# A change to a kernel

A Trainium2 kernel in raw Bass. Each change is traced through the code before it is run; then its result is given, and at the end why.

## The inputs

The reference program's inputs, by name, type and shape:

~~~text
x: float32 [16, 112, 256]
ctx_1024: float32 [16, 375, 256]
mask_Bx1xSxS2_ff1: float32 [16, 1, 112, 375]
g_xattn: float32 [2]
g_ffn: float32 [2]
L0_xattn_Wq: float32 [256, 1024]
L0_xattn_Wk: float32 [256, 1024]
L0_xattn_Wv: float32 [256, 1024]
L0_xattn_Wo: float32 [1024, 256]
L0_xattn_bo: float32 [256]
L0_ffn_w_gate: float32 [768, 256]
L0_ffn_w_up: float32 [768, 256]
L0_ffn_w_down: float32 [256, 768]
L1_xattn_wq_w: float32 [256, 256]
L1_xattn_wq_b: float32 [256]
L1_xattn_wk_w: float32 [256, 256]
L1_xattn_wk_b: float32 [256]
L1_xattn_wv_w: float32 [256, 256]
L1_xattn_wv_b: float32 [256]
L1_xattn_wo_w: float32 [256, 256]
L1_xattn_wo_b: float32 [256]
L1_ffn_norm_weight: float32 [256]
L1_ffn_router_w: float32 [8, 256]
L1_ffn_sw1: float32 [256, 1024]
L1_ffn_sb1: float32 [1024]
L1_ffn_sw2: float32 [1024, 256]
L1_ffn_sb2: float32 [256]
L1_ffn_ew1: float32 [8, 256, 1024]
L1_ffn_eb1: float32 [8, 1024]
L1_ffn_ew2: float32 [8, 1024, 256]
L1_ffn_eb2: float32 [8, 256]
~~~

## The kernel

This version passes the check below. Parts that the changes do not touch are left out, as marked.

~~~python
import concourse.bass as bass
from concourse import mybir
from contextlib import ExitStack
F32 = mybir.dt.float32
# ... lines 5 to 10 stand in the diff
B, S, D, NC = 16, 112, 256, 375
T = B * S
KD = D // 128
NKV, KV = 3, 125
H = 16
DH0, DH1 = 64, 16
IN0 = H * DH0
CK0 = IN0 // 128
FF0 = 768
OC0 = FF0 // 128
FF1 = 1024
HC1 = FF1 // 128
E = 8
MAXT = (2 * T + E * 127) // 128
ROW = D + 1 + E
PACK = 7
NPACK = (MAXT + PACK - 1) // PACK
W1N, W2N = KD * FF1, HC1 * D
WN = W1N + W2N
CH, LB = 1024, 3
QBLK = 32
TG = 4
NG = B // TG
GW = TG * S
NP = H // 2
WS = 32.0
# ... lines 37 to 42 stand in the diff
class Chain:
    def __init__(self, eng, sem):
        self.eng, self.sem, self.n = eng, sem, 0
    def __call__(self, instruction):
        self.n += 1
        instruction.then_inc(self.sem, 1)
        self.eng.wait_ge(self.sem, self.n)
def make_allocators(nc, ctx):
    def sb(name, shape, dt=F32):
        return ctx.enter_context(nc.sbuf_tensor(name, shape, dt))
    def ps(name, shape, dt=F32):
        return ctx.enter_context(nc.psum_tensor(name, shape, dt))
    def sem(name):
        return ctx.enter_context(nc.semaphore(name))
    return sb, ps, sem
def clear_semaphores(nc):
    used = sorted(nc.released_uncleared_semaphores)
    with nc.Block() as block:
        @block.gpsimd
        def _(pool):
            nc.gpsimd.sem_clear(range(used[0], used[-1] + 1))
def setup_phase(nc, A, x_res, ident32, ident16, gates, x_in, g_in):
    with ExitStack() as ctx:
        sb, ps, sem = make_allocators(nc, ctx)
        zeroed, made = sem("id_zeroed"), sem("id_made")
        block = ctx.enter_context(nc.Block())
        @block.sync
        def _(sp):
            sp.dma_start(x_res[:], A["x"].rearrange("(t p) d -> p t d", p=S)).then_inc(x_in, 16)
            for i, name in enumerate(("g_xattn", "g_ffn")):
# ... lines 73 to 81 left out
def norm_phase(nc, tag, x_res, ident32, xh, xl, n_out=None, rms_w=None, quant=None, weights=((), 0), start=None,
               quantiser=None):
    with ExitStack() as ctx:
        sb, ps, sem = make_allocators(nc, ctx)
# ... lines 86 to 93 left out
        amax, inv = sb(f"{tag}_amax", [128, 2]), sb(f"{tag}_inv", [128, 1])
        tp = ps(f"{tag}_tp", [128, 4, 512])
        loads, stage_cols = weights
        SB = 3
        stage = sb(f"{tag}_stage", [128, SB, stage_cols]) if loads else None
        arrived = [sem(f"{tag}_w_in{i}") for i in range(SB)]
        scaled, w_hi, w_lo, rms_in, tanh_done = (sem(f"{tag}_{n}") for n in (
            "scaled", "w_hi", "w_lo", "rms_in", "tanh_done"))
        chain, var_ready, std_ready = sem(f"{tag}_chain"), sem(f"{tag}_var_ready"), sem(f"{tag}_std_ready")
        xn_ready, transposed, hi_done, lo_done = (sem(f"{tag}_{n}") for n in
                                                  ("xn_ready", "transposed", "hi_done", "lo_done"))
        amax_part, amax_all = sem(f"{tag}_amax_part"), sem(f"{tag}_amax_all")
        norms = 1 if rms_w is None else 2
        if quantiser is not None:
            quantiser.allocate(sb, ps, sem)
        block = ctx.enter_context(nc.Block())
        @block.sync
        def _(sp):
# ... lines 112 to 115 left out
            for i, (src, hi, lo) in enumerate(loads):
                wait(sp, w_lo, i - (SB - 1))
                sp.dma_start(stage[:, i % SB, 0:hi.free_size()].rearrange("p (a b) -> p a b", a=src.shape[1]),
                             src).then_inc(arrived[i % SB], 16)
        @block.vector
        def _(dve):
            link = Chain(dve, chain)
            def statistics(src, epsilon, ms):
                for t in range(B):
                    last = nc.vector.bn_stats(stats[:, t, :], src[:, t, :])
# ... lines 126 to 147 left out
            statistics(x_res, 1e-5, False)
            for t in range(B):
                last = nc.vector.tensor_scalar(xn[:, t, :], x_res[:, t, :], mv[:, t, 0:1], rstd[:, t:t + 1],
                                               ALU.subtract, ALU.mult)
# ... lines 152 to 160 left out
            if quant is not None:
                link(last)
                nc.vector.tensor_reduce(amax[0:S, 0:1], xn[:], AX.XY, ALU.max,
                                        apply_absolute_value=True).then_inc(amax_part, 1)
# ... lines 165 to 169 left out
                nc.vector.tensor_scalar(xn[:], xn[:], -MAGIC, None, ALU.add).then_inc(xn_ready, B)
            for j in range(NG * KD):
                g, k = j // KD, j % KD
                dve.wait_ge(hi_done, j + 1)
                nc.vector.tensor_tensor(xl[:, k, g * GW:(g + 1) * GW], tp[:, j % 4, 0:GW],
                                        xh[:, k, g * GW:(g + 1) * GW], ALU.subtract).then_inc(lo_done, 1)
# ... lines 176 to 178 left out
        def _(pool):
            for i, (src, hi, lo) in enumerate(loads):
                pool.wait_ge(w_hi, i + 1)
                nc.gpsimd.tensor_tensor(lo, stage[:, i % SB, 0:hi.free_size()], hi, ALU.subtract).then_inc(w_lo, 1)
            if quant is not None:
                quantiser.divide(pool)
                pool.wait_ge(amax_part, 1)
                nc.gpsimd.partition_all_reduce(amax[:, 1:2], amax[:, 0:1], 128,
                                               bass.bass_isa.ReduceOp.max).then_inc(amax_all, 1)
                quantiser.multiply(pool)
        @block.scalar
        def _(act):
            def split(i):
                src, hi, lo = loads[i]
                st = stage[:, i % SB, 0:hi.free_size()]
                act.wait_ge(arrived[i % SB], 16 * (i // SB + 1))
                nc.scalar.activation(st, st, ACT.Copy, scale=WS).then_inc(scaled, 1)
                act.wait_ge(scaled, i + 1)
                nc.scalar.activation(hi, st, ACT.Copy).then_inc(w_hi, 1)
# ... lines 198 to 207 left out
            if start is not None:
                _, g_in, gates, tanh_g = start
                act.wait_ge(g_in, 32)
                nc.scalar.activation(tanh_g[:], gates[:], ACT.Tanh).then_inc(tanh_done, 1)
            for j in range(NG * KD):
                g, k = j // KD, j % KD
                act.wait_ge(transposed, j + 1)
                nc.scalar.activation(xh[:, k, g * GW:(g + 1) * GW], tp[:, j % 4, 0:GW],
                                     ACT.Copy).then_inc(hi_done, 1)
# ... lines 217 to 219 left out
        def _(pe):
            for j in range(NG * KD):
                g, k = j // KD, j % KD
                pe.wait_ge(xn_ready, TG * (g + 1))
# ... lines 224 to 233 left out
def products(nc, out, pairs):
    n = len(pairs)
    for i, (wh, wl, mh, ml) in enumerate(pairs):
        nc.tensor.matmul(out, wh, mh, start=(i == 0), stop=False)
        nc.tensor.matmul(out, wh, ml, start=False, stop=False)
        last = nc.tensor.matmul(out, wl, mh, start=False, stop=(i == n - 1))
    return last
def attention0_phase(nc, A, x_res, xh, xl, ident32, tanh_g, ctx16, start):
    SC = float(DH0) ** -0.5 / (WS * WS)
    PW = 384
    with ExitStack() as ctx:
        sb, ps, sem = make_allocators(nc, ctx)
# ... lines 246 to 256 left out
        gate = sb("a0_gate", [S, 1])
# ... lines 258 to 276 left out
        (ctx_in, bo_in, zeroed, ctx_hi, ctx_lo, scored, max_ready, exp_done,
         p_transposed, pt_hi, pt_lo, pv_done, job_done, job_hi, job_lo,
         o_ready, chain, bo_scaled, bo_added, ctx_kept) = (sem(f"a0_{n}") for n in names)
# ... lines 280 to 287 left out
        G = B * NP
# ... lines 289 to 314 left out
        def _(pe):
            def project(name, b, bank):
# ... lines 317 to 342 left out
                last.then_inc(job_done, 1)
            def job(name, b):
                i = NUMBER[name, b]
                wait(pe, job_lo, i - 1)
                if name == "K0":
                    pe.wait_ge(ctx_lo, b + 1)
                if name == "OT0":
                    pe.wait_ge(o_ready, 2 * b + 1)
                if name == "OT1":
                    pe.wait_ge(o_ready, 2 * b + 2)
                if name == "W":
                    pe.wait_ge(job_lo, NUMBER["OT1", b] + 1)
                project(name, b, i % 2)
            def scores(g):
# ... lines 357 to 360 left out
                for n, (q, k) in enumerate(((qh, kh), (qh, kl), (ql, kh))):
                    for i in range(2):
                        r = slice(64 * i, 64 * i + 64)
                        mm = nc.tensor.matmul(ps_s[:, i, 0:NC], q[r, c, p, :], k[r, c, p, :],
                                              start=(n == 0), stop=(n == 2))
                        if n == 2:
                            mm.then_inc(scored, 1)
            def transposes(g):
                for i in range(2):
                    pe.wait_ge(exp_done, 2 * g + i + 1)
                    wait(pe, pt_lo, 2 * (g - 1) + i + 1)
                    for t in range(NKV):
                        mm = nc.tensor.transpose(ps_t[:, i, t * S:(t + 1) * S],
                                                 p32[:, g % 2, i, t * KV:t * KV + 128], ident32[0:S, 0:S])
                    mm.then_inc(p_transposed, 1)
# ... lines 376 to 407 left out
        def _(act):
            def high(name, b):
                i = NUMBER[name, b]
                bank, c = i % 2, b % 2
                act.wait_ge(job_done, i + 1)
# ... lines 413 to 425 left out
            def exponentials(g):
                for i in range(2):
                    act.wait_ge(max_ready, 2 * g + i + 1)
                    h = 2 * (g % NP) + i
                    nc.scalar.activation(p32[:, g % 2, i, 0:NC], ps_s[0:S, i, 0:NC], ACT.Exp,
                                         bias=nb[:, g % 2, i:i + 1], scale=SC,
                                         accum_out=rsum[:, h:h + 1]).then_inc(exp_done, 1)
            def transposed_high(g):
                for i in range(2):
                    act.wait_ge(p_transposed, 2 * g + i + 1)
                    wait(act, pv_done, 2 * (g - 2) + i + 1)
                    nc.scalar.activation(pt[:, g % 2, i, 0, :, 0:S], ps_t[0:KV, i, 0:NKV * S].rearrange(
                        "p (t s) -> p t s", t=NKV), ACT.Copy).then_inc(pt_hi, 1)
            act.wait_ge(ctx_in, 16)
            nc.scalar.activation(cx[:, 0, 0, :, :], ctx32[:], ACT.Copy).then_inc(ctx_hi, 1)
# ... lines 441 to 443 left out
            for g in range(SLOTS):
                js = [j for j in slot_jobs(g) if j[0] != "W"]
                if 0 <= g - 1 < G:
# ... lines 447 to 449 left out
                if g < G:
# ... lines 451 to 454 left out
        def _(pool):
# ... lines 456 to 458 left out
            for b in range(B):
                nc.gpsimd.tensor_tensor(x_res[:, b, :], x_res[:, b, :], bo_g[:], ALU.add).then_inc(bo_added, 1)
            for b in range(1, B):
                c = b % 2
                pool.wait_ge(ctx_in, 16 * b + 16)
                if b >= 2:
                    pool.wait_ge(job_done, NUMBER["V12", b - 2] + 1)
                    pool.wait_ge(job_done, NUMBER["K7", b - 2] + 1)
# ... lines 467 to 469 left out
                nc.gpsimd.tensor_tensor(cx[:, c, 1, :, :], ctx32[:], cx[:, c, 0, :, :], ALU.subtract).then_inc(ctx_lo, 1)
        @block.vector
        def _(dve):
            link = Chain(dve, chain)
            def low(name, b):
                i = NUMBER[name, b]
                bank, c = i % 2, b % 2
                if name == "W":
                    dve.wait_ge(job_done, i + 1)
                    nc.vector.scalar_tensor_tensor(out=x_res[:, b, :], in0=ps_j[0:S, bank, 0:D], scalar=gate[:],
                                                   in1=x_res[:, b, :], op0=ALU.mult, op1=ALU.add).then_inc(job_lo, 1)
                    return
                dve.wait_ge(job_hi, HI_NUMBER[name, b] + 1)
                if name[0] == "V":
                    h, t = int(name[1]), int(name[2])
                    hc = slice(h * 512, (h + 1) * 512)
                    last = nc.vector.tensor_tensor(vl[:, t, hc], ps_j[0:KV, bank, :], vh[:, t, hc], ALU.subtract)
                elif name[0] == "K":
                    p = int(name[1])
                    last = nc.vector.tensor_tensor(kl[:, c, p, :], ps_j[:, bank, 0:NC], kh[:, c, p, :], ALU.subtract)
                elif name[0] == "Q":
                    p = 4 * int(name[1])
                    last = nc.vector.tensor_tensor(
                        ql[:, c, p:p + 4, 0:S], ps_j[:, bank, 0:4 * S].rearrange("p (h s) -> p h s", h=4),
                        qh[:, c, p:p + 4, 0:S], ALU.subtract)
                else:
                    k = 4 * int(name[2])
                    last = nc.vector.tensor_tensor(flat(otl[:, k:k + 4, :]), ps_j[:, bank, 0:4 * S],
                                                   flat(oth[:, k:k + 4, :]), ALU.subtract)
# ... lines 499 to 505 left out
            def transposed_low(g):
                for i in range(2):
                    dve.wait_ge(pt_hi, 2 * g + i + 1)
                    nc.vector.tensor_tensor(pt[:, g % 2, i, 1, :, 0:S], ps_t[0:KV, i, 0:NKV * S].rearrange(
                        "p (t s) -> p t s", t=NKV), pt[:, g % 2, i, 0, :, 0:S], ALU.subtract).then_inc(pt_lo, 1)
            def normalise(g):
                b, half = g // NP, (g % NP) // 4
                hh = slice(8 * half, 8 * half + 8)
# ... lines 514 to 519 left out
                    rinv[:, hh].unsqueeze(2).to_broadcast([S, 8, DH0]), ALU.mult).then_inc(o_ready, 1)
            dve.wait_ge(ctx_hi, 1)
            nc.vector.tensor_tensor(cx[:, 0, 1, :, :], ctx32[:], cx[:, 0, 0, :, :], ALU.subtract).then_inc(ctx_lo, 1)
            dve.wait_ge(bo_in, 16)
            nc.vector.tensor_scalar(bo_g[:], bo[:], tanh_g[0:S, 0:1], None, ALU.mult).then_inc(bo_scaled, 1)
            link(nc.vector.tensor_scalar(gate[:], tanh_g[0:S, 0:1], 1.0 / (WS * WS), None, ALU.mult))
            dve.wait_ge(zeroed, 4)
            for name, b in FIRST:
                low(name, b)
            dve.wait_ge(bo_added, B)
            for g in range(SLOTS):
                js = slot_jobs(g)
                if g < G:
                    maxima(g)
                for name, b in js[:1]:
                    low(name, b)
                if 0 <= g - 1 < G:
                    transposed_low(g - 1)
                if 0 <= g - 2 < G and (g - 2) % 4 == 3:
                    normalise(g - 2)
                for name, b in js[1:]:
                    low(name, b)
def feed_forward0_phase(nc, A, x_res, xh, xl, ident32, tanh_g):
    with ExitStack() as ctx:
        sb, ps, sem = make_allocators(nc, ctx)
        wup, wgt = (sb(f"f0_{n}", [128, 2, KD, FF0], F16) for n in ("wup", "wgt"))
        wdn = sb("f0_wdn", [128, 2, OC0, D], F16)
        sx = sb("f0_sx", [128, 1])
# ... lines 548 to 715 stand in the diff
        self.nc, self.A, self.out, self.ident32 = nc, A, (wup, wgt, wdn), ident32
    def allocate(self, sb, ps, sem):
        NU, ND = OC0 * D, KD * FF0
        self.cols = (slice(0, NU), slice(NU, 2 * NU), slice(2 * NU, 2 * NU + ND))
        self.w, self.q = sb("qw_w", [128, 2 * NU + ND]), sb("qw_q", [128, 2 * NU + ND])
        self.bmax, self.bscale, self.binv = (sb(f"qw_{n}", [128, (2 * NU + ND) // QBLK])
                                             for n in ("bmax", "bscale", "binv"))
        self.magic = sb("qw_magic", [128, 1])
        self.tp = ps("qw_tp", [128, 4, 512])
        self.w_in = [sem(f"qw_w_in{m}") for m in range(3)]
        (self.chain, self.scales, self.divided, self.rounded, self.whole, self.ready, self.transposed, self.hi_done,
         self.lo_done) = (sem(f"qw_{n}") for n in ("chain", "scales", "divided", "rounded", "whole", "ready",
                                                   "transposed", "hi_done", "lo_done"))
        self.groups = []
        for m in range(2):
            for k in range(KD):
                for o0 in range(0, OC0, 3):
                    self.groups.append((m, k, o0 * 128, [m * NU + o * D + k * 128 for o in range(o0, o0 + 3)]))
        for k in range(OC0):
            self.groups.append((2, k, 0, [2 * NU + o * FF0 + k * 128 for o in range(KD)]))
    def blocks(self, a, m):
        return a[:, self.cols[m]].rearrange("p (n b) -> p n b", b=QBLK)
    def per_block(self, a, m):
        c = self.cols[m]
        return a[:, c.start // QBLK:c.stop // QBLK]
    def spread(self, a, m):
        one = self.per_block(a, m)
        return one.unsqueeze(2).to_broadcast([128, one.shape[1], QBLK])
    def load(self, sp):
        for m, name in enumerate(self.NAMES):
# ... lines 746 to 748 left out
    def block_scales(self, dve):
        link = Chain(dve, self.chain)
        link(self.nc.vector.memset(self.magic[:], MAGIC))
        for m in range(3):
            dve.wait_ge(self.w_in[m], 16)
            bmax, bscale, binv = (self.per_block(a, m) for a in (self.bmax, self.bscale, self.binv))
            link(self.nc.vector.tensor_reduce(bmax, self.blocks(self.w, m), AX.X, ALU.max,
                                              apply_absolute_value=True))
# ... lines 757 to 763 left out
    def add_magic(self, act, m):
        act.wait_ge(self.divided, m + 1)
        c = self.cols[m]
        self.nc.scalar.activation(self.q[:, c], self.q[:, c], ACT.Identity, bias=self.magic[:]
                                  ).then_inc(self.rounded, 1)
    def integers(self, dve):
        for m in range(3):
            dve.wait_ge(self.rounded, m + 1)
            c = self.cols[m]
            self.nc.vector.tensor_scalar(self.q[:, c], self.q[:, c], -MAGIC, 7.0, ALU.add, ALU.min
# ... lines 774 to 779 left out
    def transpose(self, pe):
        for n, (m, k, c0, srcs) in enumerate(self.groups):
            pe.wait_ge(self.ready, m + 1)
            wait(pe, self.lo_done, n - 3)
            for i, s in enumerate(srcs):
                mm = self.nc.tensor.transpose(self.tp[:, n % 4, i * 128:(i + 1) * 128], self.q[:, s:s + 128],
                                              self.ident32[:])
            mm.then_inc(self.transposed, 1)
    def high(self, act):
        for n, (m, k, c0, srcs) in enumerate(self.groups):
            w = 128 * len(srcs)
            act.wait_ge(self.transposed, n + 1)
            self.nc.scalar.activation(self.out[m][:, 0, k, c0:c0 + w], self.tp[:, n % 4, 0:w], ACT.Copy, scale=WS
                                      ).then_inc(self.hi_done, 1)
    def low(self, dve):
        for n, (m, k, c0, srcs) in enumerate(self.groups):
            w = 128 * len(srcs)
            dve.wait_ge(self.hi_done, n + 1)
            self.nc.vector.scalar_tensor_tensor(out=self.out[m][:, 1, k, c0:c0 + w], in0=self.tp[:, n % 4, 0:w],
                                                scalar=WS, in1=self.out[m][:, 0, k, c0:c0 + w], op0=ALU.mult,
                                                op1=ALU.subtract).then_inc(self.lo_done, 1)
def attention1_phase(nc, A, x_res, xh, xl, ident32, ident16, tanh_g, ctx16, xg, out, kept, cleared):
    SC = float(DH1) ** -0.5 / (WS * WS)
# ... lines 803 to 805 left out
    VW = DH1 + 1
    PW = 384
    with ExitStack() as ctx:
        sb, ps, sem = make_allocators(nc, ctx)
        wq, wk, wv, wo = (sb(f"a1_{n}", [128, 2, KD, D], F16) for n in ("wq", "wk", "wv", "wo"))
        norm_phase(nc, "n2", x_res, ident32, xh, xl, weights=([
# ... lines 812 to 815 left out
        bias = sb("a1_bias", [128, 3, KD])
        bias_q = sb("a1_bias_q", [128, 2, KD])
        bo, bo_g = sb("a1_bo", [S, D]), sb("a1_bo_g", [S, D])
        gate = sb("a1_gate", [S, 1])
        own = sb("a1_own", [128, 2])
        neg16 = sb("a1_neg16", [128, 128], F16)
        cx = sb("a1_cx", [128, 2, 2, KD, NC], F16)
        kh, kl = sb("a1_kh", [128, 2, KD, NC], F16), sb("a1_kl", [128, 2, KD, NC], F16)
        q32 = sb("a1_q32", [128, 2, KD, S])
        qh, ql = sb("a1_qh", [128, 2, 2, KD, 128], F16), sb("a1_ql", [128, 2, 2, KD, 128], F16)
        vh, vl = sb("a1_vh", [KV, 2, NKV, H, VW], F16), sb("a1_vl", [KV, 2, NKV, H, VW], F16)
# ... lines 827 to 843 left out
        (small_in, zeroed, own_made, scored, masked, max_ready, exp_done, p_transposed, pt_hi, hi_taken, pt_lo,
         pv_done, job_done, q_masked, job_hi, job_lo, o_ready, chain, bias_ready, bo_scaled, bo_added,
         zeros_made) = (sem(f"a1_{n}") for n in names)
        ctx_in = [sem(f"a1_ctx_in{i}") for i in range(2)]
        mask_in = [sem(f"a1_mask_in{i}") for i in range(2)]
        FIRST = [("K0", 0), ("Q", 0), ("K1", 0), ("V0", 0), ("V1", 0)]
        JOBS = [("K0", 1), ("K1", 1), ("OT", -1), ("W", -1), ("Q", 1), ("V0", 1), ("V1", 1), None]
        G = B * NP
# ... lines 852 to 868 left out
        def _(sp):
            def load(b):
                if b >= 2:
                    sp.wait_ge(job_done, NUMBER["V1", b - 2] + 1)
# ... lines 873 to 882 left out
            def keep(b):
                sp.wait_ge(job_lo, NUMBER["W", b] + 1)
                sp.dma_start(out[b], x_res[:, b, :]).then_inc(kept, 16)
# ... lines 886 to 892 left out
        def _(pe):
            def job(name, b):
                i, c = NUMBER[name, b], b % 2
                wait(pe, job_lo, i)
                if name == "K0":
                    pe.wait_ge(ctx_in[c], 16 * (b // 2 + 1))
                if name == "OT":
                    pe.wait_ge(o_ready, b + 1)
                if name[0] == "V":
                    h = int(name[1])
                    hc = slice(h * HD, (h + 1) * HD)
                    for t in range(NKV):
                        kt = slice(t * KV, (t + 1) * KV)
                        last = products(nc, ps_j[0:KV, t * HD:(t + 1) * HD], [
                            (cx[:, c, 0, k, kt], cx[:, c, 1, k, kt], wv[:, 0, k, hc], wv[:, 1, k, hc])
                            for k in range(KD)])
                elif name[0] == "K":
                    h = int(name[1])
                    last = products(nc, ps_j[:, 0:NC], [
                        (wk[:, 0, k, h * 128:(h + 1) * 128], wk[:, 1, k, h * 128:(h + 1) * 128],
                         cx[:, c, 0, k, :], cx[:, c, 1, k, :]) for k in range(KD)])
                elif name == "Q":
                    for h in range(KD):
                        last = products(nc, ps_j[:, h * S:(h + 1) * S], [
                            (wq[:, 0, k, h * 128:(h + 1) * 128], wq[:, 1, k, h * 128:(h + 1) * 128],
                             xh[:, k, b * S:(b + 1) * S], xl[:, k, b * S:(b + 1) * S]) for k in range(KD)])
                elif name == "OT":
                    for k in range(KD):
                        last = nc.tensor.transpose(ps_j[:, k * S:(k + 1) * S], on[:, k * 128:(k + 1) * 128],
                                                   ident32[0:S, 0:S])
                else:
                    last = products(nc, ps_j[0:S, 0:D], [
                        (oth[:, k, :], otl[:, k, :], wo[:, 0, k, :], wo[:, 1, k, :]) for k in range(KD)])
                last.then_inc(job_done, 1)
            def scores(g):
# ... lines 928 to 931 left out
                for n, (q, k) in enumerate(((qh, kh), (qh, kl), (ql, kh))):
                    for i in range(2):
                        r = 2 * (p % 4 // 2) + i
                        rows = slice(32 * r, 32 * r + 32)
                        mm = nc.tensor.matmul(ps_s[:, i, 0:NC], q[rows, c, p % 2, half, :], k[rows, c, half, :],
                                              start=(n == 0), stop=(n == 2))
                        if n == 2:
                            mm.then_inc(scored, 1)
            def transposes(g):
                wait(pe, pt_lo, g - 1)
                for i in range(2):
                    pe.wait_ge(exp_done, 2 * g + i + 1)
                    for t in range(NKV):
                        mm = nc.tensor.matmul(ps_t[:, 2 * (g % 2) + i, t * S:(t + 1) * S],
                                              p32[:, g % 2, i, t * KV:t * KV + 128], ident32[0:S, 0:S],
                                              start=(t == 0), stop=(t == NKV - 1), is_transpose=True)
                mm.then_inc(p_transposed, 1)
            def take_high(g):
                pe.wait_ge(pt_hi, g + 1)
                for i in range(2):
                    mm = nc.tensor.matmul(ps_t[:, 2 * (g % 2) + i, 0:NKV * S], neg16[0:KV, :],
                                          pt[:, g % 2, 0, i, :, 0:S], start=False, stop=True, skip_group_check=True)
                mm.then_inc(hi_taken, 1)
            def weighted_values(g):
# ... lines 956 to 963 left out
                for i, h in enumerate(heads(p)):
                    mm = products(nc, ps_o[:, h * VW:(h + 1) * VW], [
# ... lines 966 to 983 left out
        def _(act):
            def high(name, b):
# ... lines 986 to 997 left out
                elif name == "Q":
                    for par in range(2):
                        for k in range(KD):
                            nc.scalar.activation(q32[:, par, k, :], ps_j[:, k * S:(k + 1) * S], ACT.Identity,
                                                 bias=bias_q[:, par, k:k + 1], scale=own[:, par:par + 1]
# ... lines 1003 to 1005 left out
                else:
                    for k in range(KD):
                        last = nc.scalar.activation(oth[:, k, :], ps_j[:, k * S:(k + 1) * S], ACT.Identity,
                                                    bias=bias[:, 2, k:k + 1])
                    last.then_inc(job_hi, 1)
            def exponentials(g):
                for i in range(2):
                    act.wait_ge(max_ready, 2 * g + i + 1)
                    nc.scalar.activation(p32[:, g % 2, i, 0:NC], s2[:, g % 2, i, :], ACT.Exp,
                                         bias=nb[:, g % 2, i:i + 1], scale=-1.0).then_inc(exp_done, 1)
# ... lines 1016 to 1132 left out
def moe_front_phase(nc, A, x_full, xh, xl, ident32, tanh_g, w1, w2, tile_expert, tile_hot, tile_b1, xg, out, kept,
# ... lines 1134 to 1136 left out
    SHARED = E - 1
    with ExitStack() as ctx:
        sb, ps, sem = make_allocators(nc, ctx)
# ... lines 1140 to 1156 left out
        before, ones = sb("m_before", [S, 128], F16), sb("m_ones", [S, 128], F16)
# ... lines 1158 to 1167 left out
        gate = sb("m_gate", [S, 1])
# ... lines 1169 to 1200 left out
        def staged(c):
            e, q = source(c)
            st = stage[:, c % LB, :]
            return st if q < KD else st.rearrange("p (j n) -> p j n", n=D)
        def scale_of(c):
            e, q = source(c)
            return nws[:, q:q + 1] if q < KD else WS
# ... lines 1208 to 1256 left out
        def _(pe):
            def transpose(g):
# ... lines 1259 to 1262 left out
                for k in range(KD):
                    j = g * KD + k
                    wait(pe, x_lo, j - 3)
                    for i in range(TG):
                        mm = nc.tensor.transpose(p2[:, j % 4, i * S:(i + 1) * S],
                                                 norm[:, g * TG + i, k * 128:(k + 1) * 128], ident32[0:S, 0:S])
                    mm.then_inc(x_transposed, 1)
            def route():
                pe.wait_ge(rw_ready, 1)
                pe.wait_ge(x_lo, NG * KD)
                for t in range(B):
# ... lines 1274 to 1278 left out
                    mm = nc.tensor.matmul(px[0:S, 0, c:c + 2 * E], xh[:, 1, tt], wide[1], start=False, stop=True)
                mm.then_inc(logits, 1)
            def rank():
                pe.wait_ge(consts, 6)
                pe.wait_ge(both_ready, 1)
                for i, m in enumerate((before, ones)):
                    mm = nc.tensor.matmul(px[:, 1, i * B * E:(i + 1) * B * E], m[:],
                                          both[:].rearrange("p t e -> p (t e)"), start=True, stop=True)
                mm.then_inc(ranked, 1)
            def move_weights():
                pe.wait_ge(wts_ready, 1)
                pe.wait_ge(chain, COUNTED)
                for g in range(NG):
                    wait(pe, wt_lo, g - 1)
                    for i in range(TG):
                        mm = nc.tensor.transpose(px[0:E, g % 2, i * S:(i + 1) * S], wts[:, g * TG + i, :],
# ... lines 1295 to 1306 left out
            def second(n):
# ... lines 1308 to 1317 left out
                for i in range(TG):
                    ii, r = slice(i * S, (i + 1) * S), n % RING
                    for part, (a, b) in enumerate(((hh, 0), (hh, 1), (hl, 0))):
                        mm = nc.tensor.matmul(p2[0:S, i, 0:D], a[:, r, ii], w2[:, SHARED, j, b, :],
                                              start=(j == 0 and part == 0), stop=False)
                    if j == HC1 - 1:
                        for part, (a, b) in enumerate(((0, 0), (0, 1), (1, 0))):
                            mm = nc.tensor.matmul(p2[0:S, i, 0:D], wT[:, a, g * TG + i, :], b2[:, b], start=False,
# ... lines 1326 to 1341 left out
        def _(act):
# ... lines 1343 to 1354 left out
            def hidden(n):
# ... lines 1356 to 1358 left out
                nc.scalar.activation(h32[:, n % 2, :], p1[:, n % 2, 0:GW], ACT.Relu, bias=b1[:, E, j:j + 1],
                                     scale=1.0 / WS).then_inc(relu_done, 1)
# ... lines 1361 to 1582 left out
def routed_experts_phase(nc, w1, w2, tile_expert, tile_hot, tile_b1, xg, out, ident32):
    XR, HR, YR = 3, 3, 3
    LAG = 2
    with ExitStack() as ctx:
        sb, ps, sem = make_allocators(nc, ctx)
# ... lines 1588 to 1753 left out
        sb, ps, sem = make_allocators(nc, ctx)
# ... lines 1755 to 1764 left out
        sb, ps, sem = make_allocators(nc, ctx)
        x_full = sb("x_res", [S, B, ROW])
        x_res = x_full[:, :, 0:D]
        ident32, ident16 = sb("ident32", [128, 128]), sb("ident16", [128, 128], F16)
        gates, tanh_g = sb("gates", [128, 4]), sb("tanh_g", [128, 4])
        xh, xl = sb("xh", [128, KD, T], F16), sb("xl", [128, KD, T], F16)
# ... lines 1771 to 1815 left out
~~~

## The check

Each version is built for the chip and then run in the instruction-level simulator with its race detector on. The run must end, and the outputs must be finite and agree with the reference within bounds. A version can fail by a data race, a semaphore race, a deadlock, NaN or inf, wrong values, a read of memory that it has not written, or a refusal by the build. The simulator fills memory that was never written with NaN and refuses most reads of bytes that still belong to an earlier tile.

## Change 1, to the kernel above

~~~diff
--- before.py
+++ after.py
@@ -5,6 +5,7 @@
 F16 = mybir.dt.float16
 U32 = mybir.dt.uint32
 I32 = mybir.dt.int32
+I16, U16 = mybir.dt.int16, mybir.dt.uint16
 ALU = mybir.AluOpType
 ACT = mybir.ActivationFunctionType
 AX = mybir.AxisListType
@@ -37,6 +38,7 @@
 MAGIC = 12582912.0
 QMAX = 32767.0
 UQ = 65536.0
+AHEAD = 4
 def wait(eng, sem, n):
     if not (isinstance(n, int) and n <= 0):
         eng.wait_ge(sem, n)
@@ -548,168 +550,171 @@
         norm_phase(nc, "n1", x_res, ident32, xh, xl, quant=sx,
                    quantiser=WeightQuantiser(nc, A, wup, wgt, wdn, ident32))
         U, G = sb("f0_U", [128, OC0, T]), sb("f0_G", [128, OC0, T])
-        sg_t = sb("f0_sig", [128, 2, T])
-        gmx, omx = sb("f0_gmx", [128, NG, 2]), sb("f0_omx", [128, 2, OC0])
+        u_int, g_int = sb("f0_ui", [128, OC0, T], I16), sb("f0_gi", [128, OC0, T], I16)
+        sig, sig_int = sb("f0_sig", [128, 2, T]), sb("f0_si", [128, 2, T], U16)
+        halves = U[:].rearrange("p o t -> p (o t)").bitcast(F16).rearrange("p (a g o t) -> p a g o t", a=2, g=NG, o=OC0)
+        oh, ol = halves[:, 0], halves[:, 1]
+        gmx, omx = sb("f0_gmx", [128, 2, NG]), sb("f0_omx", [128, 2, OC0])
         gate = sb("f0_gate", [S, 1])
-        m_c, m_neg = sb("f0_mc", [128, 1]), sb("f0_mneg", [128, 1])
         mx = sb("f0_mx", [128, 8])
         am = sb("f0_am", [128, 8])
         sc = sb("f0_sc", [128, 16])
-        oh, ol = sb("f0_oh", [128, NG, OC0, GW], F16), sb("f0_ol", [128, NG, OC0, GW], F16)
         pj, po = ps("f0_pj", [128, 6, 512]), ps("f0_po", [128, 2, 512])
-        names = ("job_done", "copied", "reduced", "mx_part", "mx_all", "chain", "scal", "g_rounded", "g_int",
-                 "sig_done", "u_rounded", "t_done", "g2_rounded", "w_done", "o_rounded", "o_split", "down_done",
-                 "x_done", "sig_raw", "g2_int", "o_hi")
-        (job_done, copied, reduced, mx_part, mx_all, chain, scal, g_rounded, g_int, sig_done, u_rounded, t_done,
-         g2_rounded, w_done, o_rounded, o_split, down_done, x_done,
-         sig_raw, g2_int, o_hi) = (sem(f"f0_{n}") for n in names)
-        NJ = 2 * OC0
+        names = ("job_done", "copied", "reduced", "mx_part", "mx_all", "chain", "scal", "g_rounded", "sig_raw",
+                 "sig_rounded", "gated", "u_rounded", "g2_rounded", "multiplied", "o_rounded", "o_hi", "o_split",
+                 "down_done", "x_done")
+        (job_done, copied, reduced, mx_part, mx_all, chain, scal, g_rounded, sig_raw, sig_rounded, gated, u_rounded,
+         g2_rounded, multiplied, o_rounded, o_hi, o_split, down_done, x_done) = (sem(f"f0_{n}") for n in names)
+        NJ = NG * OC0
         KU = 1.0 / WS
+        GATE, UP, GATED, OUT = range(4)
         block = ctx.enter_context(nc.Block())
+        def job(n):
+            m, r = divmod(n, NJ)
+            g, o = divmod(r, OC0)
+            return m, g, o
         @block.tensor
         def _(pe):
-            def group(g):
-                for j in range(NJ):
-                    w, o = (wup, wgt)[j // OC0], j % OC0
-                    wait(pe, copied, g * NJ + (j - 5))
-                    mm = products(nc, pj[:, j % 6, 0:GW], [
-                        (w[:, 0, k, o * 128:(o + 1) * 128], w[:, 1, k, o * 128:(o + 1) * 128],
-                         xh[:, k, bass.ds(g * GW, GW)], xl[:, k, bass.ds(g * GW, GW)]) for k in range(KD)])
-                    mm.then_inc(job_done, 1)
-            group(0)
-            with pe.Fori(1, NG) as g:
-                group(g)
+            for n in range(2 * NJ):
+                m, g, o = job(n)
+                w = (wgt, wup)[m]
+                wait(pe, copied, n - 5)
+                products(nc, pj[:, n % 6, 0:GW], [
+                    (w[:, 0, k, o * 128:(o + 1) * 128], w[:, 1, k, o * 128:(o + 1) * 128],
+                     xh[:, k, g * GW:(g + 1) * GW], xl[:, k, g * GW:(g + 1) * GW]) for k in range(KD)]
+                ).then_inc(job_done, 1)
             for t in range(B):
-                g = t // TG
+                g, i = divmod(t, TG)
                 pe.wait_ge(o_split, g + 1)
-                if t >= 2:
-                    pe.wait_ge(x_done, t - 1)
-                i = t % TG
-                mm = products(nc, po[0:S, t % 2, 0:D], [
+                wait(pe, x_done, t - 1)
+                products(nc, po[0:S, t % 2, 0:D], [
                     (oh[:, g, o, i * S:(i + 1) * S], ol[:, g, o, i * S:(i + 1) * S],
-                     wdn[:, 0, o, :], wdn[:, 1, o, :]) for o in range(OC0)])
-                mm.then_inc(down_done, 1)
-        def gate_sigmoid(act, o):
-            act.wait_ge(g_int, o + 1)
-            if o >= 2:
-                act.wait_ge(t_done, o - 1)
-            nc.scalar.activation(sg_t[:, o % 2, :], G[:, o, :], ACT.Sigmoid, scale=sc[:, 3:4]).then_inc(sig_raw, 1)
-            act.wait_ge(sig_raw, o + 1)
-            nc.scalar.activation(sg_t[:, o % 2, :], sg_t[:, o % 2, :], ACT.Identity, bias=m_c[:], scale=UQ
-                                 ).then_inc(sig_done, 1)
+                     wdn[:, 0, o, :], wdn[:, 1, o, :]) for o in range(OC0)]).then_inc(down_done, 1)
         @block.scalar
         def _(act):
-            with act.Fori(0, NG) as g:
-                for j in range(NJ):
-                    dst, o = (U, G)[j // OC0], j % OC0
-                    act.wait_ge(job_done, g * NJ + (j + 1))
-                    nc.scalar.activation(dst[:, o, bass.ds(g * GW, GW)], pj[:, j % 6, 0:GW], ACT.Copy
-                                         ).then_inc(copied, 1)
-            act.wait_ge(scal, 1)
+            def take(n):
+                m, g, o = job(n)
+                act.wait_ge(job_done, n + 1)
+                nc.scalar.activation((G, U)[m][:, o, g * GW:(g + 1) * GW], pj[:, n % 6, 0:GW], ACT.Copy
+                                     ).then_inc(copied, 1)
+            def round_gate(o):
+                if o == 0:
+                    act.wait_ge(scal, 1)
+                nc.scalar.activation(g_int[:, o, :], G[:, o, :], ACT.Copy, scale=sc[:, 2:3]).then_inc(g_rounded, 1)
+            def sigmoid(o):
+                act.wait_ge(g_rounded, o + 1)
+                wait(act, sig_rounded, o - 1)
+                nc.scalar.activation(sig[:, o % 2, :], g_int[:, o, :], ACT.Sigmoid, scale=sc[:, 3:4]
+                                     ).then_inc(sig_raw, 1)
+            for n in range(NJ + AHEAD):
+                take(n)
+            extra = [(f, o) for o in range(OC0) for f in (round_gate, sigmoid)]
+            for n in range(NJ + AHEAD, 2 * NJ):
+                take(n)
+                if extra:
+                    f, o = extra.pop(0)
+                    f(o)
+            for f, o in extra:
+                f(o)
+            act.wait_ge(scal, 3)
             for o in range(OC0):
-                nc.scalar.activation(G[:, o, :], G[:, o, :], ACT.Identity, bias=m_c[:], scale=sc[:, 2:3]
-                                     ).then_inc(g_rounded, 1)
-                if o >= 1:
-                    gate_sigmoid(act, o - 1)
-            gate_sigmoid(act, OC0 - 1)
-            act.wait_ge(scal, 2)
-            for o in range(OC0 + 1):
-                if o < OC0:
-                    nc.scalar.activation(G[:, o, :], G[:, o, :], ACT.Identity, bias=m_c[:], scale=sc[:, 5:6]
-                                         ).then_inc(g2_rounded, 1)
-                if o >= 1:
-                    act.wait_ge(g2_rounded, o)
-                    nc.scalar.activation(G[:, o - 1, :], G[:, o - 1, :], ACT.Identity, bias=m_neg[:]
-                                         ).then_inc(g2_int, 1)
-            act.wait_ge(scal, 3)
+                nc.scalar.activation(g_int[:, o, :], G[:, o, :], ACT.Copy, scale=sc[:, 5:6]).then_inc(g2_rounded, 1)
+            act.wait_ge(scal, 4)
             for g in range(NG):
                 cc = slice(g * GW, (g + 1) * GW)
-                nc.scalar.activation(G[:, :, cc], G[:, :, cc], ACT.Identity, bias=m_c[:], scale=sc[:, 7:8]
-                                     ).then_inc(o_rounded, 1)
+                nc.scalar.activation(u_int[:, :, cc], G[:, :, cc], ACT.Copy, scale=sc[:, 7:8]).then_inc(o_rounded, 1)
                 act.wait_ge(o_rounded, g + 1)
-                nc.scalar.activation(oh[:, g, :, :], G[:, :, cc], ACT.Identity, bias=m_neg[:]).then_inc(o_hi, 1)
+                nc.scalar.activation(oh[:, g], u_int[:, :, cc], ACT.Copy).then_inc(o_hi, 1)
         @block.gpsimd
         def _(pool):
-            for n in range(3):
-                k = 2 if n == 0 else 1
+            for n, c in enumerate((GATE, UP, GATED, OUT)):
                 pool.wait_ge(mx_part, n + 1)
-                c = (0, 2, 3)[n]
-                nc.gpsimd.partition_all_reduce(am[:, c:c + k], mx[:, c:c + k], 128, bass.bass_isa.ReduceOp.max
+                nc.gpsimd.partition_all_reduce(am[:, c:c + 1], mx[:, c:c + 1], 128, bass.bass_isa.ReduceOp.max
                                                ).then_inc(mx_all, 1)
-                if n == 0:
-                    pool.wait_ge(scal, 1)
+                if c == UP:
+                    pool.wait_ge(scal, 2)
                     for o in range(OC0):
-                        nc.gpsimd.tensor_scalar(U[:, o, :], U[:, o, :], sc[:, 1:2], MAGIC, ALU.mult, ALU.add
+                        nc.gpsimd.tensor_scalar(u_int[:, o, :], U[:, o, :], sc[:, 1:2], None, ALU.mult
                                                 ).then_inc(u_rounded, 1)
-        def gated(dve, link, o):
-            dve.wait_ge(sig_done, o + 1)
-            st = sg_t[:, o % 2, :]
-            link(nc.vector.tensor_scalar(st, st, -MAGIC, UQ - 1.0, ALU.add, ALU.min))
-            nc.vector.tensor_tensor(G[:, o, :], st, G[:, o, :], ALU.mult).then_inc(t_done, 1)
-            dve.wait_ge(t_done, o + 1)
-            link(nc.vector.tensor_reduce(omx[:, 0, o:o + 1], G[:, o, :], AX.X, ALU.max, apply_absolute_value=True))
-        def add_down(dve, g):
-            for t in range(g * TG, (g + 1) * TG):
-                dve.wait_ge(down_done, t + 1)
-                nc.vector.scalar_tensor_tensor(out=x_res[:, t, :], in0=po[0:S, t % 2, 0:D], scalar=gate[:],
-                                               in1=x_res[:, t, :], op0=ALU.mult, op1=ALU.add).then_inc(x_done, 1)
         @block.vector
         def _(dve):
             link = Chain(dve, chain)
-            nc.vector.memset(m_c[:], MAGIC)
-            nc.vector.memset(m_neg[:], -MAGIC)
-            with dve.Fori(0, NG) as g:
-                for i, src in enumerate((U, G)):
-                    dve.wait_ge(copied, g * NJ + (i + 1) * OC0)
-                    nc.vector.tensor_reduce(gmx[:, bass.ds(g, 1), i:i + 1].rearrange("p a b -> p (a b)"),
-                                            src[:, :, bass.ds(g * GW, GW)], AX.XY, ALU.max,
-                                            apply_absolute_value=True).then_inc(reduced, 1)
-            dve.wait_ge(reduced, 2 * NG)
-            nc.vector.tensor_reduce(mx[:, 0:2], gmx[:].rearrange("p g i -> p i g"), AX.X, ALU.max
-                                    ).then_inc(mx_part, 1)
-            dve.wait_ge(mx_all, 1)
+            def largest(n):
+                m, g = divmod(n, NG)
+                dve.wait_ge(copied, (n + 1) * OC0)
+                nc.vector.tensor_reduce(gmx[:, m, g:g + 1], (G, U)[m][:, :, g * GW:(g + 1) * GW], AX.XY, ALU.max,
+                                        apply_absolute_value=True).then_inc(reduced, 1)
+            def largest_of_all(m):
+                dve.wait_ge(reduced, (m + 1) * NG)
+                nc.vector.tensor_reduce(mx[:, m:m + 1], gmx[:, m, :], AX.X, ALU.max).then_inc(mx_part, 1)
             def scale_of(raw_max, unit, scale, inv):
                 link(nc.vector.tensor_tensor(sc[:, 15:16], raw_max, unit, ALU.mult))
                 link(nc.vector.tensor_scalar(scale, sc[:, 15:16], 1.0 / QMAX, 1e-12, ALU.mult, ALU.max))
                 link(nc.vector.reciprocal(sc[:, 14:15], scale))
-                link(nc.vector.tensor_tensor(inv, sc[:, 14:15], unit, ALU.mult))
+                return nc.vector.tensor_tensor(inv, sc[:, 14:15], unit, ALU.mult)
+            def gated_product(o):
+                dve.wait_ge(sig_raw, o + 1)
+                nc.vector.tensor_scalar(sig_int[:, o % 2, :], sig[:, o % 2, :], UQ, UQ - 1.0, ALU.mult, ALU.min
+                                        ).then_inc(sig_rounded, 1)
+                dve.wait_ge(sig_rounded, o + 1)
+                nc.vector.tensor_tensor(G[:, o, :], sig_int[:, o % 2, :], g_int[:, o, :], ALU.mult).then_inc(gated, 1)
+                dve.wait_ge(gated, 2 * o + 1)
+                nc.vector.tensor_reduce(omx[:, 0, o:o + 1], G[:, o, :], AX.X, ALU.max, apply_absolute_value=True
+                                        ).then_inc(gated, 1)
+            def product(o):
+                dve.wait_ge(g2_rounded, o + 1)
+                dve.wait_ge(u_rounded, o + 1)
+                nc.vector.tensor_tensor(G[:, o, :], u_int[:, o, :], g_int[:, o, :], ALU.mult).then_inc(multiplied, 1)
+                dve.wait_ge(multiplied, 2 * o + 1)
+                nc.vector.tensor_reduce(omx[:, 1, o:o + 1], G[:, o, :], AX.X, ALU.max, apply_absolute_value=True
+                                        ).then_inc(multiplied, 1)
+            def add_down(g):
+                for t in range(g * TG, (g + 1) * TG):
+                    dve.wait_ge(down_done, t + 1)
+                    nc.vector.scalar_tensor_tensor(out=x_res[:, t, :], in0=po[0:S, t % 2, 0:D], scalar=gate[:],
+                                                   in1=x_res[:, t, :], op0=ALU.mult, op1=ALU.add).then_inc(x_done, 1)
+            for n in range(NG):
+                largest(n)
+            largest_of_all(GATE)
             link(nc.vector.tensor_scalar(sc[:, 0:1], sx[:], KU, None, ALU.mult))
-            scale_of(am[:, 0:1], sc[:, 0:1], sc[:, 4:5], sc[:, 1:2])
-            scale_of(am[:, 1:2], sc[:, 0:1], sc[:, 3:4], sc[:, 2:3])
+            dve.wait_ge(mx_all, 1)
+            link(scale_of(am[:, GATE:GATE + 1], sc[:, 0:1], sc[:, 3:4], sc[:, 2:3]))
             nc.vector.tensor_scalar(sc[:, 9:10], sc[:, 3:4], 1.0 / UQ, None, ALU.mult).then_inc(scal, 1)
-            for o in range(OC0):
-                dve.wait_ge(g_rounded, o + 1)
-                nc.vector.tensor_scalar(G[:, o, :], G[:, o, :], -MAGIC, None, ALU.add).then_inc(g_int, 1)
-                if o >= 1:
-                    gated(dve, link, o - 1)
-            gated(dve, link, OC0 - 1)
-            nc.vector.tensor_reduce(mx[:, 2:3], omx[:, 0, :], AX.X, ALU.max).then_inc(mx_part, 1)
+            largest(NG)
+            gated_product(0)
+            gated_product(1)
+            largest(NG + 1)
+            gated_product(2)
+            gated_product(3)
+            largest(NG + 2)
+            gated_product(4)
+            largest(NG + 3)
+            largest_of_all(UP)
+            gated_product(5)
             dve.wait_ge(mx_all, 2)
-            scale_of(am[:, 2:3], sc[:, 9:10], sc[:, 6:7], sc[:, 5:6])
+            scale_of(am[:, UP:UP + 1], sc[:, 0:1], sc[:, 4:5], sc[:, 1:2]).then_inc(scal, 1)
+            dve.wait_ge(gated, 2 * OC0)
+            nc.vector.tensor_reduce(mx[:, GATED:GATED + 1], omx[:, 0, :], AX.X, ALU.max).then_inc(mx_part, 1)
+            dve.wait_ge(scal, 2)
+            dve.wait_ge(mx_all, 3)
+            link(scale_of(am[:, GATED:GATED + 1], sc[:, 9:10], sc[:, 6:7], sc[:, 5:6]))
             nc.vector.tensor_tensor(sc[:, 10:11], sc[:, 6:7], sc[:, 4:5], ALU.mult).then_inc(scal, 1)
             for o in range(OC0):
-                dve.wait_ge(g2_int, o + 1)
-                dve.wait_ge(u_rounded, o + 1)
-                nc.vector.scalar_tensor_tensor(out=G[:, o, :], in0=U[:, o, :], scalar=-MAGIC, in1=G[:, o, :],
-                                               op0=ALU.add, op1=ALU.mult).then_inc(w_done, 1)
-                dve.wait_ge(w_done, o + 1)
-                last = nc.vector.tensor_reduce(omx[:, 1, o:o + 1], G[:, o, :], AX.X, ALU.max,
-                                               apply_absolute_value=True)
-            link(last)
-            nc.vector.tensor_reduce(mx[:, 3:4], omx[:, 1, :], AX.X, ALU.max).then_inc(mx_part, 1)
-            dve.wait_ge(mx_all, 3)
-            scale_of(am[:, 3:4], sc[:, 10:11], sc[:, 8:9], sc[:, 7:8])
-            link(nc.vector.tensor_scalar(gate[:], sc[0:S, 8:9], tanh_g[0:S, 2:3], KU, ALU.mult, ALU.mult))
-            nc.vector.tensor_copy(sc[:, 11:12], sc[:, 10:11]).then_inc(scal, 1)
+                product(o)
+            dve.wait_ge(multiplied, 2 * OC0)
+            nc.vector.tensor_reduce(mx[:, OUT:OUT + 1], omx[:, 1, :], AX.X, ALU.max).then_inc(mx_part, 1)
+            dve.wait_ge(scal, 3)
+            dve.wait_ge(mx_all, 4)
+            link(scale_of(am[:, OUT:OUT + 1], sc[:, 10:11], sc[:, 8:9], sc[:, 7:8]))
+            nc.vector.tensor_scalar(gate[:], sc[0:S, 8:9], tanh_g[0:S, 2:3], KU, ALU.mult, ALU.mult).then_inc(scal, 1)
+            dve.wait_ge(scal, 4)
             for g in range(NG):
-                cc = slice(g * GW, (g + 1) * GW)
                 dve.wait_ge(o_hi, g + 1)
-                nc.vector.scalar_tensor_tensor(out=ol[:, g, :, :], in0=G[:, :, cc], scalar=-MAGIC,
-                                               in1=oh[:, g, :, :], op0=ALU.add, op1=ALU.subtract
-                                               ).then_inc(o_split, 1)
+                nc.vector.tensor_tensor(ol[:, g], u_int[:, :, g * GW:(g + 1) * GW], oh[:, g], ALU.subtract
+                                        ).then_inc(o_split, 1)
                 if g >= 1:
-                    add_down(dve, g - 1)
-            add_down(dve, NG - 1)
+                    add_down(g - 1)
+            add_down(NG - 1)
 class WeightQuantiser:
     NAMES = ("L0_ffn_w_up", "L0_ffn_w_gate", "L0_ffn_w_down")
     def __init__(self, nc, A, wup, wgt, wdn, ident32):
~~~

### Trace

1. Hunks in order.
   - `I16, U16` and `AHEAD = 4` are added.
   - Buffers: `sg_t`, separate `oh`/`ol`, `m_c`, `m_neg` go. `u_int`, `g_int` (int16), `sig`, `sig_int` (uint16) come. `oh`, `ol` become a view of `U`. `gmx` becomes [128, 2, NG].
   - Semaphores: 19 names, `NJ` is now 24.
   - PE: 48 unrolled jobs, gate before up, 6 banks of `pj`; then the down products in `po`.
   - ACT: `take`, `round_gate`, `sigmoid`, the g2 rounding, the output rounding.
   - Pool: four all-reduces, with the U rounding after the second.
   - DVE: maxima, gated products, scales, products, the `ol` split, `add_down`.

2. Names and unpacking. Both lists hold 19 entries in the same order, `job_done` to `x_done`. The semaphore `gated` does not meet a function `gated`; the new one is `gated_product`.

3. Space. Before: U and G 86016, `sg_t` 14336, `oh` and `ol` 43008, total 143360 bytes. After: 86016 + 43008 (`u_int`, `g_int`) + 14336 + 7168 = 150528. Growth is 7168 bytes. Printed live tensors: `x_res` 16960, identities 768, `xh`/`xl` 14336, FFN weights 18432, about 50.5 KB. The sum is near 201.1 KB against about 208 KiB (212992) usable, so over 11 KB remain. Top-level allocations in the omitted lines cannot be added.

4. View shape. U has 6*1792 = 10752 fp32, or 21504 fp16. The split is 2*4*6*448 = 21504, exact. `oh[:, g]` is [128, 6, 448], equal to `u_int[:, :, cc]`.

5. PE and banks. Job n writes bank n%6 after `wait(pe, copied, n - 5)`. n=6 waits for 1, the copy of job 0; n=47 waits for 42, jobs 0 to 41, and bank 5 was last used by 41. ACT takes in the same order. `po` is 2 banks: t=2 waits `x_done` 1, t=15 waits 14. That is the reader of the same bank two tiles earlier, so PE and DVE never meet there.

6. Does the interleave deadlock? ACT takes 0..27 freely. DVE's `largest(0..3)` needs `copied` 24, then Pool gives `mx_all` 1 and DVE gives `scal` 1, so `round_gate(0)` runs after take 28. Trips: take 29 with s0, 30 r1, 31 s1, 32 r2, 33 s2, 34 r3, 35 s3, 36 r4, 37 s4, 38 r5, 39 s5.
   DVE's `largest(4)` needs `copied` 30, reached at take 29. `gated_product(0)` needs s0, which gives `sig_rounded` 1, wanted by s2. `gated_product(1)` needs s1 and gives 2, wanted by s3. `largest(5)` needs 36: take 35 comes before s3 on ACT. `gated_product(2)` releases s4 and (3) releases s5. `largest(6)` needs 42 and `largest(7)` 48; after s5 ACT only takes. No cycle.

7. Sigmoid ring. ACT writes `sig[:, o % 2]` after `sig_rounded` o-1, the read of o-2. `sig_int[:, o % 2]` is rewritten by DVE for o; its reader of o-2 was awaited by `dve.wait_ge(gated, 2 * o + 1)`. `g_int[:, o]` reaches DVE through ACT's `g_rounded` wait before `sig_raw`.

8. Can `gated` be met early? In trip o, 2o increments were issued earlier, plus the product's one; 2o+1 needs every one, the previous reduction included. The same count holds for `multiplied`. The last waits are 12 = 2*6 and cover the `omx` columns.

9. G overwritten too soon? `gated_product(o)` writes G[:, o] after `sig_raw` o+1, which follows the ACT read in `round_gate(o)`. The four gate maxima finished under `reduced` 4. Later ACT reads G after `scal` 3, behind `gated` 12. `product(o)` writes G[:, o] after `g2_rounded` o+1. ACT rewrites `g_int` at `scal` 3: the DVE readers were covered by `gated` 12, and its own sigmoid reads by DVE's six `sig_raw` waits.

10. `scal` ambiguity. Could the second increment meet ACT's wait for 1? The UP scale is issued after `gated_product(5)`, which needs s5, hence ACT has already passed `scal` 1. Pool's wait for 2 needs both increments. DVE waits for 2 before the third and for 3 before the fourth. `sc[:, 14:15]`, read by the unlinked last op of `scale_of`, is rewritten only after `dve.wait_ge(scal, 2)` and, next time, behind a `link`. `sc[:, 9:10]` is also covered by `scal` 2, `sc[:, 10:11]` by `scal` 3.

11. `mx_part`/`mx_all`. DVE waits `mx_all` 1, 2, 3 before issuing `mx_part` 2, 3, 4 respectively. Pool finishes six U roundings before serving n=2; these need only `scal` 2, already given. `reduced` 8 covers the last four `gmx` columns.

12. The riskiest alias: `oh` bytes over U. The readers of U are Pool's rounding and the DVE maxima. DVE waits `u_rounded` o+1 in each `product`, up to 6, and `reduced` 8 in `largest_of_all(UP)`; both precede the `scal` 4 increment. ACT writes `oh` only after `act.wait_ge(scal, 4)`. `ol` follows `o_hi`. ACT's overwrite of `u_int` needs DVE's product reads finished; `dve.wait_ge(multiplied, 2 * OC0)` stands before `scal` 4.

13. Down path. `u_int` comes from ACT and DVE reads it after `o_hi` g+1, itself after ACT's `o_rounded` wait. PE waits `o_split` g+1. `gate` is read by DVE after `dve.wait_ge(scal, 4)`.

14. Values. The range is |G*inv| up to 32767, within int16 apart from fp32 noise; `sig*65536` is capped at 65535, within uint16. The products are still computed in fp32, as the Trainium skill's VectorE page states for integer operands, and both inputs are below 2^24. Splitting an int below 2^15 into fp16 leaves a residue of at most 8, exact. The old magic constant rounded to nearest even; the new form relies on fp32-to-int conversion on write. The Trainium skill does not say how that rounds. Truncation would shift by up to one step in 32767.

15. Operand rules. Pool touches only SBUF. ACT.Copy now takes a [128,1] scale; the Trainium skill's ScalarE page allows scale as an immediate or a per-partition pointer and does not bar it for Copy. int16 and uint16 inputs go to SBUF-side DVE and ACT operands, none to PSUM.

16. Weighing. No race, ambiguous wait or cycle was found. The riskiest new access is ACT's `oh` write over U, closed by the `u_rounded` waits in `product` before the `scal` 4 increment. What remains is the conversion rounding and a builder objection to mixed integer operands, neither shown by any line. The forecast is a pass.

Verdict before the run: it passes the check (chance of passing: 83 in 100).

### Result

The version passed the check. It also gave the right result on a Trainium2 chip.

## Why change 1 passed

A near version deadlocked:

~~~text
DeadlockException: Deadlock detected!
simulate(): machine quiescent with 68 timeline(s) still parked — deadlock:
  core 0 I-12974: parked on SemWait { wait: SyncWait { sync_type: semaphore, id: 173, ant_name: Some("f0_copied"), wait_mode: sem_ge_imm, wait_value: Some(35), wait_reg: None }, receive_overhead_ns: 29 }
  core 0 I-129
~~~

From that version to this one:

~~~diff
--- before.py
+++ after.py
@@ -682,15 +682,16 @@
             nc.vector.tensor_scalar(sc[:, 9:10], sc[:, 3:4], 1.0 / UQ, None, ALU.mult).then_inc(scal, 1)
             largest(NG)
+            gated_product(0)
+            gated_product(1)
             largest(NG + 1)
-            gated_product(0)
+            gated_product(2)
+            gated_product(3)
             largest(NG + 2)
-            gated_product(1)
+            gated_product(4)
             largest(NG + 3)
             largest_of_all(UP)
-            gated_product(2)
+            gated_product(5)
             dve.wait_ge(mx_all, 2)
             scale_of(am[:, UP:UP + 1], sc[:, 0:1], sc[:, 4:5], sc[:, 1:2]).then_inc(scal, 1)
-            for o in range(3, OC0):
-                gated_product(o)
             dve.wait_ge(gated, 2 * OC0)
             nc.vector.tensor_reduce(mx[:, GATED:GATED + 1], omx[:, 0, :], AX.X, ALU.max).then_inc(mx_part, 1)
~~~

The easiest place to break is the interleaving of ACT's `take(n)` with its sigmoids. `wait(act, sig_rounded, o - 1)` stops sigmoid 2 until the first rounding, while DVE's `largest(n)` waits for `copied` at `(n + 1) * OC0`.

With `AHEAD = 4`, sigmoid 2 comes after take 33, when `copied` is 34. `largest(NG + 1)` needs 36. DVE must therefore issue `gated_product(0)` first, and this version does. Sigmoid 3 comes after take 35, at 36 copies, and `gated_product(1)` has already been issued. `largest(NG + 1)` then passes and releases `gated_product(2)` and `gated_product(3)`, which sigmoids 4 (copied 38) and 5 (copied 40) need before `largest(NG + 2)` reaches its 42.

The near version put `largest(NG + 1)` ahead of `gated_product(0)`. ACT then stays at 34 copies waiting for `sig_rounded` 1, and DVE waits for 36. PE job 40 waits for `n - 5` = 35, which is the `f0_copied` wait of 35 in the message. The message does not name the other two parties; this cycle is derived from the printed code and accounts for the printed value exactly. The rule comes from the code: each engine issues in order, so a wait may not stand ahead of the instruction that its signaller needs before it can send that signal.

The trace in hindsight. The forecast was right. Step 6 decided it, with the copy counts 30, 36, 42 and 48 set against sigmoids 2 to 5. The passes in the simulator and on the chip settle step 14's doubt about integer conversion, within the check's bounds, and step 16's doubt about the builder and mixed integer operands. Step 3's space total did not include the left-out top-level allocations, as it said; the build accepted the version. Step 12's aliasing of `oh` over U stands on printed waits.

To carry over. When two engines' in-order streams are interleaved by hand, set the cumulative count reached at each wait beside the position of the instruction that answers it. Here that means comparing `copied` at each sigmoid with the threshold of every `largest` ahead of the matching `gated_product`.
